# A change to a kernel

A Trainium2 kernel in Tile for eight cores. Each change is traced through the code before it is run; then its result is given, and at the end why.

## The inputs

From the reference program:

~~~python
kernel_name = 'mk_seq_preln_d1_jaxref_r4_1d669d'
~~~

The reference program's inputs, by name, type and shape, before any split over the cores:

~~~text
L0_attn_x: bfloat16 [8, 1024, 256]
L0_attn_ln_g: bfloat16 [256]
L0_attn_ln_b: bfloat16 [256]
L0_attn_W_in: bfloat16 [256, 1024]
L0_attn_conv_w: bfloat16 [512, 1, 4]
L0_attn_conv_b: bfloat16 [512]
L0_attn_W_xproj: bfloat16 [512, 96]
L0_attn_W_dt: bfloat16 [64, 512]
L0_attn_b_dt: bfloat16 [512]
L0_attn_A_log: bfloat16 [512, 16]
L0_attn_D_param: bfloat16 [512]
L0_attn_W_out: bfloat16 [512, 256]
L0_ffn_Wg: bfloat16 [256, 8]
L0_ffn_bg: bfloat16 [8]
L0_ffn_W1: bfloat16 [8, 256, 512]
L0_ffn_b1: bfloat16 [8, 512]
L0_ffn_W2: bfloat16 [8, 512, 256]
L0_ffn_b2: bfloat16 [8, 256]
L0_ffn_gamma: bfloat16 [256]
L0_ffn_beta: bfloat16 [256]
~~~

## The kernel

This version passes the check below.

~~~python
import contextlib
from concourse import mybir
from concourse.masks import make_identity
F = mybir.ActivationFunctionType
A = mybir.AluOpType
BF = mybir.dt.bfloat16
F32 = mybir.dt.float32
ET = mybir.EngineType
TCS = [256, 256, 256, 128, 128]
NCH = len(TCS)
OFF = [sum(TCS[:i]) for i in range(NCH)]
NTS = [t // 128 for t in TCS]
SPU = [512 // t for t in TCS]
UPK = [16 // k for k in SPU]
NUS = [4 * k for k in UPK]
QUICK = [False, False, False, True, True]
GU = [sum(NUS[:i]) for i in range(NCH + 1)]
NST = 16
SEQ = 1024
EPS = 1e-5
def input_shard_spec():
    return {"L0_attn_x": (("core_a", "core_b", "hbm"), None, None)}
def kernel(tc, ins, outs):
    nc = tc.nc
    V, S, P, T = nc.vector, nc.scalar, nc.gpsimd, nc.tensor
    out = outs[0]
    p = {k.replace("L0_", ""): v for k, v in ins.items()}
    x = p["attn_x"]
    events = []
    def at(t, f, *a):
        events.append((t, len(events), f, a))
    with contextlib.ExitStack() as es:
        cst = es.enter_context(tc.sbuf_pool(name="cst", bufs=1))
        sb = es.enter_context(tc.sbuf_pool(name="sb", bufs=2))
        ps = es.enter_context(tc.psum_pool(name="ps", bufs=1))
        def mm():
            return ps.tile([128, 512], F32, name="mm", tag="m", bufs=6)
        xt = cst.tile([128, 8, 256], BF, name="xt")
        xv = x[0, :, :].rearrange("(b q) d -> q b d", q=128)
        Win = cst.tile([128, 2, 1024], BF, name="Win")
        winv = p["attn_W_in"][:, :].rearrange("(k q) n -> q k n", q=128)
        rows = cst.tile([16, 128], BF, name="rows")
        cwr = sb.tile([1, 2048], BF, name="cwr", tag="dg", bufs=4)
        nk = cst.tile([128, 512], BF, name="nk")
        V.memset(nk[:], -1.0 / 256)
        nc.sync.dma_start(out=xt[:, 0:2, :], in_=xv[:, 0:2, :])
        nc.scalar.dma_start(out=Win[:, :, 0:512], in_=winv[:, :, 0:512])
        nc.sync.dma_start(out=cwr[:], in_=p["attn_conv_w"][:, :, :].rearrange("a b c -> b (a c)"))
        r0 = 0
        rowidx = {}
        for nm, ap, eng in (("g", p["attn_ln_g"], nc.sync), ("b", p["attn_ln_b"], nc.sync), ("cb", p["attn_conv_b"], nc.scalar), ("bdt", p["attn_b_dt"], nc.sync), ("D", p["attn_D_param"], nc.sync)):
            k = ap.shape[0] // 128
            eng.dma_start(out=rows[r0:r0 + k, :], in_=ap[:].rearrange("(k q) -> k q", q=128))
            rowidx[nm] = r0
            r0 += k
        nc.scalar.dma_start(out=Win[:, :, 512:], in_=winv[:, :, 512:])
        Alog = cst.tile([128, 4, NST], BF, name="Alog")
        nc.gpsimd.dma_start(out=Alog[:], in_=p["attn_A_log"][:, :].rearrange("(k q) n -> q k n", q=128))
        Wxp = cst.tile([128, 4, 96], BF, name="Wxp")
        nc.sync.dma_start(out=Wxp[:], in_=p["attn_W_xproj"][:, :].rearrange("(k q) n -> q k n", q=128))
        Wdt = cst.tile([64, 512], BF, name="Wdt")
        nc.sync.dma_start(out=Wdt[:], in_=p["attn_W_dt"][:, :])
        nc.sync.dma_start(out=xt[:, 2:8, :], in_=xv[:, 2:8, :])
        I = cst.tile([128, 128], BF, name="I")
        I2 = cst.tile([128, 128, 2], BF, name="I2")
        ones = cst.tile([1, 128], BF, name="ones")
        mhalf = cst.tile([128, 16], F32, name="mhalf")
        neg = cst.tile([128, 128], BF, name="neg")
        sel = cst.tile([32, 32], BF, name="sel")
        sel1 = cst.tile([8, 8, 128], BF, name="sel1")
        vec = cst.tile([128, 16], F32, name="vec")
        cws = sb.tile([128, 4, 512], BF, name="cws", tag="Cb", bufs=4)
        dD = cst.tile([128, 4, 128], BF, name="dD")
        Wc = [cst.tile([128, 2, 512], BF, name=f"Wc{k}") for k in range(4)]
        u = cst.tile([128, 4, SEQ], BF, name="u")
        z = cst.tile([128, 4, SEQ], BF, name="z")
        dl = cst.tile([128, 4, SEQ], BF, name="dl")
        hT = cst.tile([128, 2, 4 + SEQ], BF, name="hT")
        xr = cst.tile([128, 8, 256], BF, name="xr")
        h = cst.tile([128, 8, 256], BF, name="h")
        Bt = cst.tile([128, 8, 16], BF, name="Bt")
        Aneg = cst.tile([128, 4, NST], F32, name="Aneg")
        bs = cst.tile([128, 8, 6], F32, name="bs")
        mv = cst.tile([128, 8, 2], F32, name="mv")
        q = cst.tile([128, 2, 8], F32, name="q")
        qk = cst.tile([128, 4, 8], F32, name="qk")
        cdram = nc.dram_tensor("cdram", [NST, SEQ], BF)
        st = [dict() for _ in range(NCH)]
        W = {}
        def col(nm, i):
            return vec[:, rowidx[nm] + i:rowidx[nm] + i + 1]
        def consts0():
            V.memset(mhalf[:], -0.5)
            P.memset(neg[:], -1.0)
            V.memset(ones[:], 1.0)
            V.memset(hT[:, :, 0:4], 0.0)
            make_identity(nc, I[:])
        at(-5.0, consts0)
        def warm(n):
            pt = ps.tile([128, 512], F32, name="acc", tag="acc", bufs=1)
            for i in range(n):
                T.matmul(pt[:], lhsT=nk[:, 0:128], rhs=nk[:], start=True, stop=True)
        def vecs():
            pr = mm()
            T.matmul(pr[:, 0:16], lhsT=rows[:, :], rhs=I[:16, :16], start=True, stop=True)
            V.tensor_copy(vec[:], pr[:, 0:16])
        def cwp(k):
            pt = mm()
            T.matmul(pt[:], lhsT=ones[:], rhs=cwr[:].rearrange("o (c k) -> o k c", k=4)[:, k, :], start=True, stop=True)
            S.activation(cws[:, k, :], pt[:], F.Copy)
        def wcmul(i):
            k, kt = i // 2, i % 2
            (P if i in (3, 5) else V).tensor_tensor(Wc[k][:, kt, :], Win[:, kt, 0:512], cws[:, k, :], A.mult)
        def late_loads(after0):
            def ld(name, shape, src):
                after = W.get("after", after0)
                t = cst.tile(shape, BF, name=name)
                i = nc.sync.dma_start(out=t[:], in_=src)
                tc.add_manual_dep(i.ins, after.ins.name, mybir.DependencyInfo(mybir.DependencyClass.Sync, mybir.DependencyReason.DATA), reason="late load")
                W[name] = t
            ld("b1", [32, 128], p["ffn_b1"][:, :].rearrange("e (a f) -> (e a) f", f=128))
            ld("Wout", [128, 4, 256], p["attn_W_out"][:, :].rearrange("(k q) n -> q k n", q=128))
            ld("Wg", [128, 2, 8], p["ffn_Wg"][:, :].rearrange("(k q) n -> q k n", q=128))
            ld("b2", [8, 256], p["ffn_b2"][:, :])
            ld("gam", [128, 256], p["ffn_gamma"][:].rearrange("(a d) -> a d", a=1).broadcast_to([128, 256]))
            ld("bet", [128, 256], p["ffn_beta"][:].rearrange("(a d) -> a d", a=1).broadcast_to([128, 256]))
            ld("bg", [1, 8], p["ffn_bg"][:].rearrange("(a d) -> a d", a=1))
            ld("W1", [128, 8, 2, 512], p["ffn_W1"][:, :, :].rearrange("e (k q) f -> q e k f", q=128))
            W["ld"] = ld
        def lateconst():
            V.tensor_copy(I2[:], I[:].rearrange("q (t o) -> q t o", o=1).broadcast_to([128, 128, 2]))
            P.tensor_scalar(sel[:], I[0:32, 0:32], 1.0 / 256, None, A.mult)
            P.tensor_copy(sel1[:], I[0:8, 0:8].rearrange("q (e o) -> q e o", o=1).broadcast_to([8, 8, 128]))
        def lateconst2():
            for k in range(4):
                P.tensor_scalar(dD[:, k, :], I[:], col("D", k), None, A.mult)
        def w1fold(lo, hi):
            if lo == 0:
                cell["fold"] = mm()
                T.matmul(cell["fold"][:, 0:32], lhsT=W["b1"][:, :], rhs=sel[:], start=True, stop=False, skip_group_check=True)
            for j in range(4 * lo, 4 * hi):
                for kt in range(2):
                    T.matmul(cell["fold"][:, j:j + 1], lhsT=W["W1"][:, j // 4, kt, j % 4 * 128:(j % 4 + 1) * 128], rhs=nk[:, 0:1], start=False, stop=j == 31 and kt == 1, skip_group_check=True)
        def w1fold2():
            v = cst.tile([128, 32], BF, name="fv")
            S.activation(v[:], cell["fold"][:, 0:32], F.Copy)
            cell["fv"] = v
        def w1fold2b():
            pt = mm()
            T.matmul(pt[:32, 0:128], lhsT=cell["fv"][:], rhs=I[:], start=True, stop=True)
            cell["fold2"] = pt
        def w1fold3():
            vt = cst.tile([32, 128], BF, name="fvt")
            S.activation(vt[:], cell["fold2"][:32, 0:128], F.Copy)
            cell["vd"] = nc.dram_tensor("vdram", [32, 128], BF)
            nc.sync.dma_start(out=cell["vd"][:, :], in_=vt[:])
        def w1fold4(e):
            nc.gpsimd.dma_start(out=W["W1"][:, e, :, :], in_=cell["vd"][4 * e:4 * e + 4, :].rearrange("(p o a) f -> p o (a f)", p=1, o=1).broadcast_to([128, 2, 512]), accum_op=A.add)
        def pstat(lo, hi):
            for b in range(lo, hi):
                V.bn_stats(bs[:, b, :], xt[:, b, :])
            for b in range(lo, hi):
                V.bn_aggr(mv[:, b, :], bs[:, b, :])
            V.tensor_scalar(q[:, 0, lo:hi], mv[:, lo:hi, 1], 1.0 + EPS, EPS * EPS, A.mult, A.add)
        def ppow(lo, hi):
            P.tensor_tensor(q[:, 0, lo:hi], q[:, 0, lo:hi], mhalf[:, :hi - lo], A.pow)
        def pq1(lo, hi):
            V.tensor_scalar(q[:, 1, lo:hi], mv[:, lo:hi, 1], EPS, None, A.add)
        def pq1p(lo, hi):
            P.tensor_tensor(q[:, 1, lo:hi], q[:, 1, lo:hi], mhalf[:, :hi - lo], A.pow)
        def pq1b(lo, hi):
            V.tensor_scalar(qk[:, 1, lo:hi], q[:, 1, lo:hi], 1.0, None, A.add)
            V.scalar_tensor_tensor(qk[:, 2, lo:hi], mv[:, lo:hi, 0], -1.0, q[:, 1, lo:hi], A.mult, A.mult)
        def ph(lo, hi):
            V.scalar_tensor_tensor(qk[:, 0, lo:hi], mv[:, lo:hi, 0], -1.0, q[:, 0, lo:hi], A.mult, A.mult)
            for b in range(lo, hi):
                i = V.tensor_scalar(h[:, b, :], xt[:, b, :], q[:, 0, b:b + 1], qk[:, 0, b:b + 1], A.mult, A.add)
            return i
        def pxr(lo, hi):
            for b in range(lo, hi):
                P.tensor_scalar(xr[:, b, :], xt[:, b, :], qk[:, 1, b:b + 1], qk[:, 2, b:b + 1], A.mult, A.add)
        def phT(c, cell):
            pt = mm()
            for k in range(2):
                for b in range(2):
                    T.matmul(pt[:, k * 256 + b * 128:k * 256 + (b + 1) * 128], lhsT=h[:, 2 * c + b, k * 128:(k + 1) * 128], rhs=I[:], start=True, stop=True)
            cell["hT", c] = pt
        def phT2(c, cell):
            for k in range(2):
                if c == 0 and k == 1:
                    S.activation(hT[:, k, 4:260], cell["hT", c][:, 256:512], F.Identity, scale=col("g", k), bias=col("b", k))
                    continue
                V.tensor_scalar(hT[:, k, 4 + c * 256:260 + c * 256], cell["hT", c][:, k * 256:(k + 1) * 256], col("g", k), col("b", k), A.mult, A.add)
        def pu(c, kp, cell):
            pt = mm()
            t0 = c * 256
            for kk in range(2):
                k = 2 * kp + kk
                i = 0
                for tap in range(4):
                    for kt in range(2):
                        T.matmul(pt[:, kk * 256:(kk + 1) * 256], lhsT=Wc[tap][:, kt, k * 128:(k + 1) * 128], rhs=hT[:, kt, 1 + tap + t0:257 + tap + t0], start=i == 0, stop=i == 7)
                        i += 1
            cell["u", c, kp] = pt
        def pu2(c, kp, cell, func):
            for kk in range(2):
                k = 2 * kp + kk
                S.activation(u[:, k, c * 256:(c + 1) * 256], cell["u", c, kp][:, kk * 256:(kk + 1) * 256], func, bias=col("cb", k))
        def pz(c, kp, cell):
            pt = mm()
            for kk in range(2):
                k = 2 * kp + kk
                for kt in range(2):
                    T.matmul(pt[:, kk * 256:(kk + 1) * 256], lhsT=Win[:, kt, 512 + k * 128:512 + (k + 1) * 128], rhs=hT[:, kt, 4 + c * 256:260 + c * 256], start=kt == 0, stop=kt == 1)
            cell["z", c, kp] = pt
        def pz2(c, kp, cell, func):
            S.activation(z[:, 2 * kp:2 * kp + 2, c * 256:(c + 1) * 256], cell["z", c, kp][:].rearrange("q (k t) -> q k t", k=2), func)
        def pdbc(c, cell):
            ts = slice(c * 256, (c + 1) * 256)
            pt = mm()
            for k in range(4):
                T.matmul(pt[:96, :256], lhsT=Wxp[:, k, :], rhs=u[:, k, ts], start=k == 0, stop=k == 3)
            pb = pt[:, 256:288]
            for b in range(2):
                for k in range(4):
                    T.matmul(pb[:, b * 16:(b + 1) * 16], lhsT=u[:, k, c * 256 + b * 128:c * 256 + (b + 1) * 128], rhs=Wxp[:, k, 64:80], start=k == 0, stop=k == 3)
            cell["dbc", c], cell["pB", c] = pt, pb
        def pdbc2(c, cell):
            ts = slice(c * 256, (c + 1) * 256)
            dbc = sb.tile([96, 256], BF, name="dbc")
            V.tensor_copy(dbc[:], cell["dbc", c][:96, :256])
            V.tensor_copy(Bt[:, 2 * c:2 * c + 2, :], cell["pB", c][:, :32].rearrange("q (b n) -> q b n", n=16))
            cell["dbcs", c] = dbc
            nc.sync.dma_start(out=cdram[:, ts], in_=dbc[80:96, :])
        def pdt(c, kp, cell):
            pt = mm()
            for kk in range(2):
                k = 2 * kp + kk
                T.matmul(pt[:, kk * 256:(kk + 1) * 256], lhsT=Wdt[:, k * 128:(k + 1) * 128], rhs=cell["dbcs", c][0:64, :], start=True, stop=True)
            cell["dt", c, kp] = pt
        def pdt2(c, kp, cell, func):
            for kk in range(2):
                k = 2 * kp + kk
                S.activation(dl[:, k, c * 256:(c + 1) * 256], cell["dt", c, kp][:, kk * 256:(kk + 1) * 256], func, bias=col("bdt", k))
        def aneg():
            S.activation(Aneg[:], Alog[:], F.Exp)
        def aneg2():
            V.tensor_scalar(Aneg[:], Aneg[:], -1.0, None, A.mult)
        def q0(c):
            d = st[c]
            o, n = OFF[c], TCS[c]
            d["du"] = sb.tile([128, 4, 256], BF, name="du", bufs=1)
            d["duT"] = sb.tile([128, 2, 512], BF, name="duT")
            V.tensor_tensor(d["du"][:, :, :n], dl[:, :, o:o + n], u[:, :, o:o + n], A.mult)
        def qT(c, b):
            d = st[c]
            pt = mm()
            for k in range(4):
                T.matmul(pt[:, k * 128:(k + 1) * 128], lhsT=d["du"][:, k, b * 128:(b + 1) * 128], rhs=I[:], start=True, stop=True)
            d["pT", b] = pt
        def qT2(c, b):
            if c == 0 and b == 0:
                V.tensor_copy(st[c]["duT"][:, b, :], st[c]["pT", b][:])
            else:
                S.activation(st[c]["duT"][:, b, :], st[c]["pT", b][:], F.Copy)
        def qg(c, b, lo=0, hi=8):
            if lo == 0:
                st[c].setdefault("dg", {})[b] = sb.tile([128, 8, 128, 2], BF, name="dg", tag="dg", bufs=4)
            V.tensor_tensor(
                st[c]["dg"][b][:, lo:hi], I2[:].rearrange("q t (o l) -> q o t l", o=1).broadcast_to([128, hi - lo, 128, 2]),
                Bt[:, OFF[c] // 128 + b, 2 * lo:2 * hi].rearrange("q (h o l) -> q h o l", o=1, l=2).broadcast_to([128, hi - lo, 128, 2]), A.mult)
        def qa0(c):
            a0 = sb.tile([128, 4, NST], F32, name="a0")
            V.tensor_tensor(a0[:], Aneg[:], dl[:, :, OFF[c]:OFF[c] + 1].broadcast_to([128, 4, NST]), A.mult)
            st[c]["a0"] = a0
        def qa1(c):
            S.activation(st[c]["a0"][:], st[c]["a0"][:], F.Exp)
        def qC(c):
            n = TCS[c]
            w = 2048 // n
            st[c]["Cb"] = []
            for j in range(16 // w):
                t = sb.tile([128, 2048], BF, name="Cb", tag="Cb", bufs=4)
                W["after"] = nc.sync.dma_start(out=t[:].rearrange("q (n t) -> q n t", t=n), in_=cdram[w * j:w * j + w, OFF[c]:OFF[c] + n].rearrange("(a n) t -> a n t", a=1).broadcast_to([128, w, n]))
                st[c]["Cb"].append(t)
            if c == 0:
                W["ld"]("W2", [128, 8, 4, 256], p["ffn_W2"][:, :, :].rearrange("e (k q) f -> q e k f", q=128))
        NR = 12
        def un(c, i):
            return i // UPK[c], SPU[c] * (i % UPK[c])
        def sbegin(c):
            d = st[c]
            d["carry"] = sb.tile([128, 4, NST], BF, name="carry")
            d["yz"] = sb.tile([128, 4, 256], BF, name="yz")
            if c == 0:
                pairs = [cst.tile([128, 1024], BF, name=f"rg{i}") for i in range(NR // 2)]
                W["ring"] = [pairs[i // 2][:, i % 2 * 512:i % 2 * 512 + 512] for i in range(NR)]
                for t in pairs:
                    V.memset(t[:].rearrange("q (n t) -> q n t", n=4)[:, :, 0:1], 0.0)
                fl = [xt[:].rearrange("q b d -> q (b d)")[:, i * 1024:(i + 1) * 1024] for i in range(2)]
                fl += [w[:].rearrange("q k c -> q (k c)") for w in Wc] + [Win[:, i, :] for i in range(2)] + [hT[:, i, 0:1024] for i in range(2)]
                W["a34"] = fl + [t[:] for t in pairs]
        def sexp(c, i):
            k, n0 = un(c, i)
            n = TCS[c]
            if c == 3:
                a = W["a34"][i]
                for j in range(4):
                    S.activation(a.rearrange("q (h s t) -> q h s t", h=2, t=128)[:, :, j, 1:], dl[:, k, OFF[c]:OFF[c] + 256].rearrange("q (h t) -> q h t", t=128)[:, :, 1:], F.Exp, scale=Aneg[:, k, n0 + j:n0 + j + 1])
                return
            a = W["ring"][(GU[c] + i) % NR].rearrange("q (n t) -> q n t", t=n)
            for j in range(SPU[c]):
                S.activation(a[:, j, 1:], dl[:, k, OFF[c] + 1:OFF[c] + n], F.Exp, scale=Aneg[:, k, n0 + j:n0 + j + 1])
        def azero(i):
            V.memset(W["a34"][i].rearrange("q (s t) -> q s t", t=128)[:, :, 0:1], 0.0)
        def scorr(c, k):
            st[c]["corr", k] = sb.tile([128, NST], BF, name="corr")
            P.tensor_tensor(st[c]["corr", k][:], st[c]["a0"][:, k, :], st[c - 1]["carry"][:, k, :], A.mult)
        def sm(c, i):
            d = st[c]
            k, n0 = un(c, i)
            m = ps.tile([128, 512], F32, name="m", tag="m", bufs=6)
            for _ in range(PAD.get((c, i), 0)):
                T.matmul(m[:], lhsT=nk[:, 0:128], rhs=nk[:], start=True, stop=True)
            ops = []
            for j in range(SPU[c]):
                for b in range(NTS[c]):
                    n = n0 + j
                    ops.append((j * TCS[c] + b * 128, 128, d["duT"][:, b, k * 128:(k + 1) * 128], d["dg"][b][:, n // 2, :, n % 2]))
                if c > 0:
                    ops.append((j * TCS[c], 1, I[:], d["corr", k][:, n0 + j:n0 + j + 1]))
            for jj, (o, wd, lt, rh) in enumerate(ops):
                T.matmul(m[:, o:o + wd], lhsT=lt, rhs=rh, start=jj == 0, stop=jj == len(ops) - 1, skip_group_check=True)
            d["m", i] = m
        def sscan(c, i):
            d = st[c]
            if i % 4 == 0:
                d["s", i // 4] = sb.tile([128, 4, 512], BF, name="s", bufs=3)
            if c < 3:
                V.tensor_tensor_scan(d["s", i // 4][:, i % 4, :], W["ring"][(GU[c] + i) % NR], d["m", i][:], 0.0, A.mult, A.add)
            else:
                V.tensor_tensor_scan(d["s", i // 4][:, i % 4, :], W["a34"][i][:, (c - 3) * 512:(c - 2) * 512], d["m", i][:], 0.0, A.mult, A.add)
        def sr(c, i):
            d = st[c]
            k, n0 = un(c, i)
            n = TCS[c]
            r = sb.tile([128, 512], BF, name="r", bufs=6)
            eng = V if (c == NCH - 1 and i in (11, 13, 15)) else P
            o = n0 * n % 2048
            eng.tensor_tensor(r[:], d["s", i // 4][:, i % 4, :], d["Cb"][n0 * n // 2048][:, o:o + 512], A.mult)
            d["r", i] = r
            if i % 4 == 3 and c + 1 < NCH:
                lo = SPU[c] * (i // 4 * 4 % UPK[c])
                P.tensor_copy(d["carry"][:, k, lo:lo + 4 * SPU[c]], d["s", i // 4][:].rearrange("q a (n t) -> q (a n) t", t=n)[:, :, n - 1])
        def sy(c, i):
            d = st[c]
            k, n0 = un(c, i)
            n, g = TCS[c], SPU[c]
            if i % 16 == 0:
                d["y"] = ps.tile([128, 512], F32, name="y", tag="y", bufs=1)
                for e in range(g):
                    T.matmul(d["y"][:, e * n:(e + 1) * n], lhsT=dD[:, k + e, :], rhs=u[:, k + e, OFF[c]:OFF[c] + n], start=e == 0, stop=False, skip_group_check=True)
            for j in range(g):
                T.matmul(d["y"][:, (k % g) * n:(k % g + 1) * n], lhsT=I[:], rhs=d["r", i][:, j * n:(j + 1) * n], start=False, stop=i % 16 == 15 and j == g - 1, skip_group_check=True)
        def syz(c, kp):
            d = st[c]
            n, g = TCS[c], SPU[c]
            V.tensor_tensor(d["yz"][:, g * kp:g * kp + g, :n], d["y"][:].rearrange("q (k t) -> q k t", k=g), z[:, g * kp:g * kp + g, OFF[c]:OFF[c] + n], A.mult)
        def ln_stats(c, src):
            d = st[c]
            NT, n = NTS[c], TCS[c]
            b_ = sb.tile([128, 2, 6], F32, name="bst2")
            m_ = sb.tile([128, 2, 2], F32, name="mv2")
            d["lq"] = sb.tile([128, 2, 2], F32, name="lq")
            d["lm"] = m_
            for b in range(NT):
                V.bn_stats(b_[:, b, :], src(b))
            for b in range(NT):
                V.bn_aggr(m_[:, b, :], b_[:, b, :])
            V.tensor_scalar(d["lq"][:, 0, :NT], m_[:, :NT, 1], EPS, None, A.add)
        def ln_pow(c):
            d = st[c]
            NT, n = NTS[c], TCS[c]
            P.tensor_tensor(d["lq"][:, 0, :NT], d["lq"][:, 0, :NT], mhalf[:, :NT], A.pow)
        def ln_nb(c):
            d = st[c]
            NT, n = NTS[c], TCS[c]
            V.scalar_tensor_tensor(d["lq"][:, 1, :NT], d["lm"][:, :NT, 0], -1.0, d["lq"][:, 0, :NT], A.mult, A.mult)
        def m1(c):
            d = st[c]
            NT, n = NTS[c], TCS[c]
            pt = mm()
            for b in range(NT):
                o = pt[:, b * 256:(b + 1) * 256]
                for k in range(4):
                    T.matmul(o, lhsT=d["yz"][:, k, b * 128:(b + 1) * 128], rhs=W["Wout"][:, k, :], start=k == 0, stop=False)
                T.matmul(o, lhsT=I[:], rhs=xr[:, OFF[c] // 128 + b, :], start=False, stop=True)
            d["p1"] = pt
        def m1b(c):
            d = st[c]
            NT, n = NTS[c], TCS[c]
            d["x2"] = sb.tile([128, 2, 256], F32, name="x2", bufs=1)
            S.activation(d["x2"][:].rearrange("q b d -> q (b d)")[:, :NT * 256], d["p1"][:, :NT * 256], F.Copy)
        def m2(c):
            d = st[c]
            NT, n = NTS[c], TCS[c]
            d["xf"] = sb.tile([128, 2, 256], BF, name="xf")
            d["x2b"] = sb.tile([128, 2, 256], BF, name="x2b")
            for b in range(NT):
                if c < NCH - 1:
                    S.activation(d["xf"][:, b, :], d["x2"][:, b, :], F.Identity, scale=d["lq"][:, 0, b:b + 1], bias=d["lq"][:, 1, b:b + 1])
                else:
                    V.tensor_scalar(d["xf"][:, b, :], d["x2"][:, b, :], d["lq"][:, 0, b:b + 1], d["lq"][:, 1, b:b + 1], A.mult, A.add)
        def m2b(c):
            d = st[c]
            NT, n = NTS[c], TCS[c]
            P.tensor_tensor(d["x2b"][:, :NT], d["x2"][:, :NT], W["bet"][:].rearrange("q (o d) -> q o d", o=1).broadcast_to([128, NT, 256]), A.add)
        def m3(c):
            d = st[c]
            NT, n = NTS[c], TCS[c]
            pt = mm()
            for k in range(2):
                for b in range(NT):
                    T.matmul(pt[:, k * n + b * 128:k * n + (b + 1) * 128], lhsT=d["xf"][:, b, k * 128:(k + 1) * 128], rhs=I[:], start=True, stop=True)
            d["p3"] = pt
        def m3b(c):
            d = st[c]
            NT, n = NTS[c], TCS[c]
            d["xfp"] = sb.tile([128, 2, 256], BF, name="xfp")[:, :, :n]
            S.activation(d["xfp"], d["p3"][:, :2 * n].rearrange("q (k t) -> q k t", k=2), F.Copy, bias=1.0)
        def m4(c):
            d = st[c]
            NT, n = NTS[c], TCS[c]
            pt = mm()
            for b in range(NT):
                for k in range(2):
                    T.matmul(pt[:, b * 8:b * 8 + 8], lhsT=d["xfp"][:, k, b * 128:(b + 1) * 128], rhs=W["Wg"][:, k, :], start=k == 0, stop=False)
                    T.matmul(pt[:, b * 8:b * 8 + 8], lhsT=neg[:], rhs=W["Wg"][:, k, :], start=False, stop=False)
                T.matmul(pt[:, b * 8:b * 8 + 8], lhsT=ones[:], rhs=W["bg"][:], start=False, stop=True)
            d["p4"] = pt
        def m4b(c):
            d = st[c]
            NT, n = NTS[c], TCS[c]
            nt = NT
            lg = sb.tile([128, 2, 8], F32, name="lg")[:, :nt]
            top = sb.tile([128, 2, 8], F32, name="top")[:, :nt]
            d["lg"], d["top"] = lg, top
            d["ex"] = sb.tile([128, 2, 8], F32, name="ex")[:, :nt]
            V.tensor_copy(lg, d["p4"][:, :nt * 8].rearrange("q (b e) -> q b e", e=8))
            for b in range(nt):
                V.max(top[:, b, :], lg[:, b, :])
            V.tensor_tensor(d["ex"], lg, top[:, :, 0:1].broadcast_to([128, nt, 8]), A.subtract)
        def m4e(c):
            d = st[c]
            S.activation(d["ex"], d["ex"], F.Exp)
        def m4c(c):
            d = st[c]
            NT, n = NTS[c], TCS[c]
            nt = NT
            w = sb.tile([128, 2, 8], F32, name="w")[:, :nt]
            sm_ = sb.tile([128, 2, 1], F32, name="sm")[:, :nt]
            d["wb"] = sb.tile([128, 2, 8], BF, name="wb")[:, :nt]
            V.tensor_tensor(w, d["lg"], d["top"][:, :, 1:2].broadcast_to([128, nt, 8]), A.is_ge)
            V.tensor_tensor(w, w, d["ex"], A.mult)
            V.reduce_sum(sm_, w, axis=mybir.AxisListType.X)
            V.reciprocal(sm_, sm_[:])
            V.tensor_tensor(d["wb"], w, sm_.broadcast_to([128, nt, 8]), A.mult)
        def m5(c):
            d = st[c]
            NT, n = NTS[c], TCS[c]
            pw = mm()
            for b in range(NT):
                T.matmul(pw[:8, b * 128:(b + 1) * 128], lhsT=d["wb"][:, b, :], rhs=I[:], start=True, stop=True)
            d["pw"] = pw
        def m5b(c):
            d = st[c]
            NT, n = NTS[c], TCS[c]
            d["wT"] = sb.tile([8, 256], BF, name="wT")[:, :n]
            V.tensor_copy(d["wT"], d["pw"][:8, :n])
        def m5c(c):
            d = st[c]
            n = TCS[c]
            dr = nc.dram_tensor(f"wdram{c}", [8, n], BF)
            nc.sync.dma_start(out=dr[:, :], in_=d["wT"])
            d["wB"] = sb.tile([128, 8, 256], BF, name="wB", bufs=1)[:, :, :n]
            nc.sync.dma_start(out=d["wB"], in_=dr[:, :].rearrange("(o e) t -> o e t", o=1).broadcast_to([128, 8, n]))
        def m6(c):
            d = st[c]
            NT, n = NTS[c], TCS[c]
            tag = "acc" if c < NCH - 1 else "y"
            d["acc"] = ps.tile([128, 512], F32, name=tag, tag=tag, bufs=1)
            for b in range(NT):
                o = d["acc"][:, b * 256:(b + 1) * 256]
                T.matmul(o, lhsT=d["wT"][:, b * 128:(b + 1) * 128], rhs=W["b2"][:], start=b == 0, stop=False, skip_group_check=True)
                T.matmul(o, lhsT=I[:], rhs=d["xf"][:, b, :], start=False, stop=False, skip_group_check=True)
        def wsel(c, e):
            n, g = TCS[c], SPU[c]
            pt = mm()
            for j in range(g):
                T.matmul(pt[:, j * n:(j + 1) * n], lhsT=sel1[:, e + j, :], rhs=st[c]["wT"], start=True, stop=True)
                st[c]["ws", e + j] = pt[:, j * n:(j + 1) * n]
            st[c]["wp", e] = pt
        def wselb(c, e):
            n, g = TCS[c], SPU[c]
            if e == 0:
                st[c]["wB"] = sb.tile([128, 8, 256], BF, name="wB", bufs=1)[:, :, :n]
            S.activation(st[c]["wB"][:, e:e + g, :], st[c]["wp", e][:].rearrange("q (j t) -> q j t", t=n), F.Copy)
        def mxe(c, e):
            d = st[c]
            n = TCS[c]
            xe = sb.tile([128, 2, 256], BF, name="xe", bufs=3)
            src = d["ws", e] if c == NCH - 1 else d["wB"][:, e, :]
            V.tensor_tensor(xe[:, :, :n], d["xfp"], src.rearrange("q (a t) -> q a t", a=1).broadcast_to([128, 2, n]), A.mult)
            d["xe", e] = xe
        def mw1(c, e, fp):
            d = st[c]
            n, g = TCS[c], SPU[c]
            pt = mm() if c < NCH - 1 or e % 2 else ps.tile([128, 512], F32, name="m", tag="m", bufs=6)
            for ff in range(g):
                fi = g * fp + ff
                for kt in range(2):
                    T.matmul(pt[:, ff * n:(ff + 1) * n], lhsT=W["W1"][:, e, kt, fi * 128:(fi + 1) * 128], rhs=d["xe", e][:, kt, :n], start=kt == 0, stop=kt == 1)
            d["ph", e, fp] = pt
        def mrelu(c, e, fp):
            d = st[c]
            hh = sb.tile([128, 512], BF, name="hh", bufs=4)
            if (c == NCH - 1 and e % 2):
                V.tensor_scalar(hh[:], d["ph", e, fp][:], 0.0, None, A.max)
            else:
                S.activation(hh[:], d["ph", e, fp][:], F.Relu)
            d["hh", e, fp] = hh
        def mw2(c, e, fp):
            d = st[c]
            n, g = TCS[c], SPU[c]
            last = e == 7 and fp == 4 // g - 1
            for b in range(NTS[c]):
                for ff in range(g):
                    T.matmul(d["acc"][:, b * 256:(b + 1) * 256], lhsT=d["hh", e, fp][:, ff * n + b * 128:ff * n + (b + 1) * 128], rhs=W["W2"][:, e, g * fp + ff, :], start=False, stop=last and b == NTS[c] - 1 and ff == g - 1, skip_group_check=True)
        def m9(c):
            d = st[c]
            NT, n = NTS[c], TCS[c]
            o = sb.tile([128, 2, 256], BF, name="o")
            d["o"] = o
            for b in range(NT):
                if c < NCH - 1:
                    S.activation(o[:, b, :], d["acc"][:, b * 256:(b + 1) * 256], F.Identity, scale=d["lq"][:, 0, b:b + 1], bias=d["lq"][:, 1, b:b + 1])
                else:
                    V.tensor_scalar(o[:, b, :], d["acc"][:, b * 256:(b + 1) * 256], d["lq"][:, 0, b:b + 1], d["lq"][:, 1, b:b + 1], A.mult, A.add)
        def m10(c):
            d = st[c]
            NT, n = NTS[c], TCS[c]
            o = d["o"]
            E = P if c < NCH - 1 else V
            E.tensor_tensor(o[:, :NT], o[:, :NT], W["gam"][:].rearrange("q (o d) -> q o d", o=1).broadcast_to([128, NT, 256]), A.mult)
            E.tensor_tensor(o[:, :NT], o[:, :NT], d["x2b"][:, :NT], A.add)
        def gather(c):
            d = st[c]
            NT, n = NTS[c], TCS[c]
            if c == NCH - 1:
                ev = h[:]
            else:
                ev = sb.tile([128, 4096], BF, name="ev", bufs=1)[:, :8 * NT * 256].rearrange("q (r f) -> q r f", r=8)
            with tc.collective(replica_groups=[list(range(8))], shared_outs=[ev], sems=1) as cc:
                (recv,) = cc.sems
                cc.remote_dma_broadcast_einops(ev, d["o"][:].rearrange("q b d -> q (b d)")[:, :NT * 256], remote_sem=recv, repeat="R p f -> S p R f")
                cc.wait_inc(recv, 16, acquire=[ev])
            for b in range(NT):
                for hf in range(2 if c == NCH - 1 else 1):
                    w = 8 if c < NCH - 1 else 4
                    (nc.scalar if hf else nc.sync).dma_start(
                        out=out[hf * w:hf * w + w, OFF[c] + b * 128:OFF[c] + (b + 1) * 128, :].rearrange("r q d -> q r d"), in_=ev[:, hf * w:hf * w + w, b * 256:(b + 1) * 256])
        cell = {}
        PAD = {}
        at(-4.9, warm, 6)
        for k in range(4):
            at(-4.8 + .01 * k, cwp, k)
        at(-4.6, pstat, 0, 2)
        def phf():
            late_loads(ph(0, 2))
        at(-4.55, ppow, 0, 2)
        at(-4.5, phf)
        at(-4.45, phT, 0, cell)
        for i, tw in enumerate((-4.44, -4.43, -4.42, -4.41, -4.2, -4.2, -4.19, -4.18)):
            at(tw, wcmul, i)
        at(-4.4, vecs)
        at(-4.3, phT2, 0, cell)
        at(-4.25, warm, 4)
        at(-4.0, aneg)
        at(-3.99, lateconst)
        at(-3.98, aneg2)
        at(-3.9, pstat, 2, 8)
        at(-3.89, ppow, 2, 8)
        at(-3.88, pq1, 0, 8)
        at(-3.87, pq1p, 0, 8)
        at(-3.86, lateconst2)
        at(-3.75, ph, 2, 8)
        at(-3.74, pq1b, 0, 8)
        for kp in range(2):
            at(-3.8 + .2 * kp, pu, 0, kp, cell)
            at(-3.7 + .2 * kp, pu2, 0, kp, cell, F.Silu)
        at(-3.2, pdbc, 0, cell)
        at(-3.15, pdbc2, 0, cell)
        at(-3.12, warm, 6)
        for kp in range(2):
            at(-3.1 + .1 * kp, pdt, 0, kp, cell)
            at(-3.05 + .1 * kp, pdt2, 0, kp, cell, F.Softplus)
        at(-2.9, warm, 8)
        at(-2.9, qC, 0)
        at(-2.8, qg, 0, 0, 0, 8)
        at(-2.8, qg, 0, 1, 0, 3)
        at(-2.7, q0, 0)
        for b in range(2):
            at(-2.2 + .02 * b, qT, 0, b)
            at(-2.15 + .02 * b, qT2, 0, b)
        at(-2.14, sexp, 0, 0)
        at(-2.3, sbegin, 0)
        tasks = {}
        X = {'corr': -38.417, 'exp': 17.143, 'e3s': 0.541, 'e3': -46.922, 'sm': 9.209, 'sr': 34.715, 'sy': 1.321, 'syz': -30.399, 'P1': 2.439, 'P2': 32.703, 'P3': 49.193, 'Q': 21.234, 'fold': 19.969, 'fold4': 156.646, 'fold4s': 10.381, 'M': [4.32, -3.81, 2.22, 10.18, -27.11], 'span': [7.73, 7.81, 4.66, 7.4, 2.85], 'te': [11.54, 31.78, 10.39, 29.45, 74.02], 'xe': 35.631, 'mw2': 1.932, 't2': 54.216, 'w': 0.002, 'xr': 66.627, 'xrs': 74.493}
        def key(f, a):
            return (f.__name__,) + tuple(v for v in a if isinstance(v, int))
        def task(pr, eng, dur, f, *a, deps=(), acq=(), rel=(), lat=0.0, fset=None, lock=None, k=None):
            k = k or key(f, a)
            assert k not in tasks, k
            tasks[k] = dict(pr=pr, eng=eng, dur=dur, f=f, a=a, deps=[d for d in deps if d], acq=acq, rel=rel, lat=lat, fset=fset, lock=lock)
        free = dict(m=6, mlead=4, s=3, r=6, y=1, acc=1, hh=4, xe=3, wB=1, x2=1, du=0, duT=1, dg=1, corr=2, Cb=1, a0=2)
        U = 1.5
        TT = [U * GU[c] for c in range(NCH + 1)]
        GRP = [0, 1, 2, 3, 3]
        def unit(g):
            c = max(j for j in range(NCH) if GU[j] <= g)
            return c, g - GU[c]
        for c in range(NCH):
            T0, g, n = TT[c], GRP[c], NUS[c]
            for k in range(4):
                if c > 0:
                    last = UPK[c] * (k + 1) - 1
                    pk = [("sr", c - 1, i) for i in range(UPK[c - 1] * k, UPK[c - 1] * (k + 1)) if i % 4 == 3]
                    task(T0 + U * (UPK[c] * k - X["corr"]), "Pool", .15, scorr, c, k, deps=[("qa1", c)] + pk, acq=["corr"], rel=["a0"] if k == 3 else ())
            for i in range(n):
                t = T0 + U * i
                k = i // UPK[c]
                if c < 3 and c + i:
                    gu = GU[c] + i - NR
                    task(t - X["exp"], "ACT", .8, sexp, c, i, fset="exp", deps=[("pdt2", g, k // 2) if g else None, ("sscan",) + unit(gu) if gu >= 0 else None])
                elif c == 3:
                    dp = [("pxr", 7, 8)] if i < 2 else [("pz", 3, 1), ("pu", 3, 1)] if i < 10 else [("sscan", 2, 21 + 2 * (i - 10)), ("sscan", 2, 20 + 2 * (i - 10))]
                    task(T0 + X["e3s"] * i - X["e3"], "ACT", 1.6, sexp, c, i, fset="exp", deps=dp + [("pdt2", 3, 0), ("pdt2", 3, 1)])
                    task(t - 6, "DVE", .08, azero, i, deps=dp)
                task(t - X["sm"], "PE", .36, sm, c, i, acq=["m", "mlead"], rel=["corr"] if c and i % UPK[c] == UPK[c] - 1 else (), deps=([("qT2", c, b) for b in range(NTS[c])] if c else []) + [("qg", c, b) + ((3, 8) if c == 0 and b else ()) for b in range(NTS[c]) if c or (b == 1 and i % 8 > 2)] + [("scorr", c, k) if c else None])
                if i == n - 1:
                    tasks["sm", c, i]["rel"] = list(tasks["sm", c, i]["rel"]) + ["duT"] + ["dg"]
                task(t, "DVE", 1.12, sscan, c, i, deps=[("sexp", min(c, 3), i), ("sm", c, i), ("azero", i) if c >= 3 else None], acq=["s"] if i % 4 == 0 else (), rel=["m", "mlead"])
                onv = (c == NCH - 1 and i in (11, 13, 15))
                task(t + X["sr"], "DVE" if onv else "Pool", .35 if onv else 1.11 + (.3 if i % 4 == 3 else 0), sr, c, i, deps=[("sscan", c, i), ("qC", c)] + [("sr", c, j) for j in (i - 1, i - 2, i - 3) if i % 4 == 3], acq=["r"], rel=(["s"] if i % 4 == 3 else []) + (["Cb"] if i == n - 1 else []))
                task(t + X["sy"], "PE", .3 + (.35 if i % 16 == 0 else 0), sy, c, i, deps=[("sr", c, i), ("sy", c, i - 1) if i else None], acq=["y"] if i % 16 == 0 else (), rel=["r"])
                if i % 16 == 15:
                    task(t + X["syz"], "DVE", .6, syz, c, i // 16, deps=[("sy", c, i), ("pz2", g, 0), ("pz2", g, 1)], rel=["y"])
        def timeP(c, t):
            task(t, "PE", .35, phT, c, cell, acq=["m"])
            task(t + 1.2, "DVE", .92, phT2, c, cell, deps=[("phT", c)], rel=["m"])
            for kp in range(2):
                task(t + 2.6 + 2.4 * kp, "PE", 2.3, pu, c, kp, cell, deps=[("phT2", c), ("phT2", c - 1) if c > 1 else None], acq=["m"])
                task(t + 6.0 + .01 * kp, "ACT", .72, pu2, c, kp, cell, F.Silu, deps=[("pu", c, 0), ("pu", c, 1), ("pz", c, 0)], rel=["m"], fset="silu", lock=("silu", c))
                task(t + 5.0 + 1.4 * kp, "PE", .57, pz, c, kp, cell, deps=[("phT2", c)], acq=["m"])
                task(t + 6.2 + .2 * kp, "ACT", .5, pz2, c, kp, cell, F.Silu, deps=[("pz", c, kp)], rel=["m"], fset="silu", lock=("silu", c))
            task(t + 7.3, "PE", .75, pdbc, c, cell, deps=[("pu2", c, 0), ("pu2", c, 1)], acq=["m"])
            task(t + 7.5, "DVE", .45, pdbc2, c, cell, deps=[("pdbc", c)], rel=["m"])
            for kp in range(2):
                task(t + 7.7 + .5 * kp, "PE", .32, pdt, c, kp, cell, deps=[("pdbc2", c)], acq=["m"])
                task(t + 8.5 + .01 * kp, "ACT", .72, pdt2, c, kp, cell, F.Softplus, deps=[("pdt", c, 0), ("pdt", c, 1)], rel=["m"], fset="softplus", lock=("sp", c))
        def timeQ(c):
            g, T0 = GRP[c], TT[c] - X["Q"]
            task(T0 - 40, "SP", 0, qC, c, deps=[("pdbc2", g)], acq=["Cb"], lat=7.0)
            task(T0 - 12, "DVE", .6 if NTS[c] == 2 else .34, q0, c, deps=[("pdt2", g, 0), ("pdt2", g, 1)], acq=["du", "duT"])
            for b in range(NTS[c]):
                task(T0 - 11.5, "PE", .3, qT, c, b, deps=[("q0", c)], acq=["m"], rel=["du"] if b == NTS[c] - 1 else ())
                task(T0 - 11, "ACT", .48, qT2, c, b, deps=[("qT", c, b)], rel=["m"])
                task(T0 - 11 + 3 * b, "DVE", 1.14, qg, c, b, deps=[("pdbc2", g)], acq=["dg"] if b == 0 else ())
            task(T0 - 10.0, "DVE", .14, qa0, c, deps=[("pdt2", g, 0), ("pdt2", g, 1)], acq=["a0"])
            task(T0 - 9.5, "ACT", .2, qa1, c, deps=[("qa0", c)], fset="exp")
        task(0.0, "DVE", .8, qg, 0, 1, 3, 8)
        for kp in range(2):
            task(9.0, "PE", .57, pz, 0, kp, cell, acq=["m"])
            task(9.5, "ACT", .5, pz2, 0, kp, cell, F.Silu, deps=[("pz", 0, kp)], rel=["m"], fset="silu", lock=("silu", 1))
        timeP(1, X["P1"])
        timeP(2, X["P2"])
        timeP(3, X["P3"])
        for c in range(1, NCH):
            timeQ(c)
        for b in range(8):
            task(X["xr"] + X["xrs"] * b, "Pool", .6, pxr, b, b + 1)
        for j in range(8):
            task(X["fold"] + j, "PE", .5, w1fold, j, j + 1, acq=["m"] if j == 0 else (), deps=[("w1fold", j - 1, j) if j else ("at", 20)])
        task(34, "ACT", .13, w1fold2, deps=[("w1fold", 7, 8)], rel=["m"])
        task(34, "PE", .1, w1fold2b, deps=[("w1fold2",)], acq=["m"])
        task(34, "ACT", .2, w1fold3, deps=[("w1fold2b",)], rel=["m"], lat=2.5)
        for e in range(8):
            task(X["fold4"] + X["fold4s"] * e, "Pool", 1.0, w1fold4, e, deps=[("w1fold3",)], lat=4.0)
        def timeM(c):
            last = c == NCH - 1
            t = TT[c + 1] + X["M"][c]
            NT = NTS[c]
            two = NT == 2
            task(t, "PE", .7 * NT, m1, c, deps=[("syz", c, j) for j in range(NUS[c] // 16)] + [("pxr", OFF[c] // 128 + b, OFF[c] // 128 + b + 1) for b in range(NT)], acq=["m"])
            task(t, "ACT", .27 * NT, m1b, c, deps=[("m1", c), ("ln_stats", c) if last else None], rel=["m"], acq=["x2"])
            src = "p1" if last else "x2"
            def lnx():
                ln_stats(c, lambda b: st[c]["p1"][:, b * 256:(b + 1) * 256] if last else st[c]["x2"][:, b, :])
            task(t, "DVE", .45 * NT + .15, lnx, deps=[("m1", c) if last else ("m1b", c)], k=("ln_stats", c))
            task(t, "Pool", .68, ln_pow, c, deps=[("ln_stats", c)])
            task(t, "DVE", .1, ln_nb, c, deps=[("ln_pow", c)])
            task(t, "DVE" if last else "ACT", .4 * NT, m2, c, deps=[("ln_nb", c), ("m1b", c)])
            task(t, "Pool", .6 * NT, m2b, c, deps=[("m2", c)], rel=["x2"])
            task(t, "PE", .16 * NT, m3, c, deps=[("m2", c)], acq=["m"])
            task(t, "ACT", .25 * NT, m3b, c, deps=[("m3", c)], rel=["m"])
            task(t, "PE", .15 * NT, m4, c, deps=[("m3b", c)], acq=["m"])
            task(t, "DVE", .6, m4b, c, deps=[("m4", c)], rel=["m"])
            task(t, "ACT", .11, m4e, c, deps=[("m4b", c)], fset="exp")
            task(t, "DVE", .8, m4c, c, deps=[("m4e", c)])
            task(t, "PE", .1 * NT, m5, c, deps=[("m4c", c)], acq=["m"])
            task(t, "DVE", .2 + .08 * NT, m5b, c, deps=[("m5", c)], rel=["m"])
            task(t + .2, "PE", .3 * NT, m6, c, deps=[("m5b", c)], acq=["y" if last else "acc"])
            if not QUICK[c]:
                task(t + .2, "SP", 0, m5c, c, deps=[("m5b", c)], acq=["wB"], lat=7.5)
            g = SPU[c]
            span = X["span"][c]
            for e in range(8):
                s_ = t + X["te"][c] + span * e
                if e % g == 0 and QUICK[c]:
                    task(t + .1 * e, "PE", .3, wsel, c, e, deps=[("m5b", c)], acq=["m"] + (["wB"] if e == 0 and not last else []))
                    if not last:
                        task(t + .1 * e, "ACT", .48, wselb, c, e, deps=[("wsel", c, e), ("wselb", c, e - g) if e else None], rel=["m"])
                task(s_ - X["xe"], "DVE", .34, mxe, c, e, deps=[("wsel" if last else "wselb", c, e // g * g) if QUICK[c] else ("m5c", c), ("m3b", c), ("mxe", c, e - 1) if e else None], acq=["xe"], rel=(["m"] if last and e % g == g - 1 else []) + (["wB"] if e == 7 and not last else []))
                nf = 4 // g
                for fp in range(nf):
                    pv = ("mw1", c, e, fp - 1) if fp else ("mw1", c, e - 1, nf - 1) if e else None
                    task(s_, "PE", .6, mw1, c, e, fp, deps=[("mxe", c, e), ("w1fold4", e), pv], acq=["m"], rel=["xe"] if fp == nf - 1 else ())
                    v = last and e % 2
                    task(s_, "DVE" if v else "ACT", .6 if v else .48, mrelu, c, e, fp, deps=[("mw1", c, e, fp)], acq=["hh"], rel=["m"])
                    pv = ("mw2", c, e, fp - 1) if fp else ("mw2", c, e - 1, nf - 1) if e else None
                    task(s_ + X["mw2"], "PE", .57, mw2, c, e, fp, deps=[("mrelu", c, e, fp), ("m6", c), pv], rel=["hh"])
            def lna():
                ln_stats(c, lambda b: st[c]["acc"][:, b * 256:(b + 1) * 256])
            def lnap():
                ln_pow(c)
            def lnan():
                ln_nb(c)
            t2 = t + X["t2"]
            task(t2, "DVE", .45 * NT + .15, lna, deps=[("mw2", c, 7, 4 // g - 1), ("m2", c)], k=("lna", c))
            task(t2, "Pool", .68, lnap, deps=[("lna", c)], k=("lnap", c))
            task(t2, "DVE", .1, lnan, deps=[("lnap", c)], k=("lnan", c))
            task(t2, "DVE" if last else "ACT", .45 * NT, m9, c, deps=[("lnan", c)], rel=["y" if last else "acc"])
            task(t2, "DVE" if last else "Pool", .4 * NT if last else 1.15 * NT, m10, c, deps=[("m9", c), ("m2b", c)])
            task(t2 + (0 if last else 6), "Pool", .1, gather, c, deps=[("m10", c), ("gather", c - 1) if c else None], lat=4.0)
        for c in range(NCH):
            timeM(c)
        done = {("at", 20): 20.0, ("qC", 0): 6.5, ("sexp", 0, 0): 2.4}
        avail = dict(ACT=2.8, DVE=2.4, PE=2.9, Pool=0.0, SP=0.0)
        fset, lock = "exp", None
        locks = {}
        for k, v in tasks.items():
            if v["lock"]:
                locks.setdefault(v["lock"], set()).add(k)
            for d in v["deps"]:
                assert d in tasks or d in done, (k, d)
        pools = {r: [0.0] * n for r, n in free.items()}
        pools["du"] = [0.0]
        order = []
        succ = {}
        need = {}
        cand = {}
        for k, v in tasks.items():
            ds = [d for d in v["deps"] if d not in done]
            need[k] = len(set(ds))
            for d in set(ds):
                succ.setdefault(d, []).append(k)
            if not ds:
                cand[k] = max([0.0] + [done[d] for d in v["deps"]])
        while cand:
            best = None
            for k, ready in cand.items():
                v = tasks[k]
                if v["eng"] == "ACT" and lock and v["lock"] != lock and (v["fset"] or v["lock"]):
                    continue
                ready = max(ready, avail[v["eng"]])
                ok = True
                for r in v["acq"]:
                    if not pools[r]:
                        ok = False
                        break
                    ready = max(ready, min(pools[r]))
                if not ok:
                    continue
                c_ = ready + X["w"] * v["pr"]
                if best is None or c_ < best[0]:
                    best = (c_, k, ready)
            assert best, sorted(cand)[:30]
            k, ready0 = best[1], best[2]
            v = tasks[k]
            dur = v["dur"]
            if v["eng"] == "ACT" and v["fset"] and v["fset"] != fset:
                dur += 1.28
                fset = v["fset"]
            for r in v["acq"]:
                pools[r].remove(min(pools[r]))
            end = ready0 + dur
            avail[v["eng"]] = end
            done[k] = end + .22 + v["lat"]
            for r in v["rel"]:
                pools[r].append(end + .2)
            if v["lock"]:
                lock = v["lock"]
                locks[lock].discard(k)
                if not locks[lock]:
                    lock = None
            del cand[k]
            for d in succ.get(k, ()):
                need[d] -= 1
                if not need[d]:
                    cand[d] = max(done[x] for x in tasks[d]["deps"])
            order.append((ready0, len(order), v["f"], v["a"], k))
        assert len(order) == len(tasks)
        pe = sorted((s, done[k] - .22 - tasks[k]["lat"], k) for s, _, _, _, k in order if tasks[k]["eng"] == "PE")
        prev = 0.0
        for j, (s, e, k) in enumerate(pe):
            if k[0] == "sm":
                busy = min(sum(max(0.0, min(b, x + 3.4) - max(a, x)) for a, b, _ in pe) for x in (s - 3.4, s - 1.7, s))
                gap = s - prev
                if busy < 2.4 and gap > .25:
                    PAD[k[1:]] = min(5, int(gap / .23))
            prev = e
        events.sort(key=lambda e: e[:2])
        order.sort(key=lambda e: e[:2])
        with tc.manual_schedule(engines={ET.Activation, ET.DVE, ET.PE, ET.Pool}):
            for _, _, f, a in events:
                f(*a)
            for _, _, f, a, k in order:
                if k[0] == "qa0" or k[:3] == ("sexp", 0, 0):
                    pass
                if k[0] == "qa0":
                    sbegin(k[1])
                f(*a)
~~~

## The check

Each version is built for the chip and then run in the instruction-level simulator with its race detector on. The run must end, and the outputs must be finite and agree with the reference within bounds. A version can fail by a data race, a semaphore race, a deadlock, NaN or inf, wrong values, a read of memory that it has not written, or a refusal by the build. The simulator fills memory that was never written with NaN and refuses most reads of bytes that still belong to an earlier tile. Tile gives a tile its slot at its first write; tiles of one tag take their slots in the order in which the code first writes them, while other ready work may be reordered; a deadlock over slots is found when the kernel is built.

## Change 1, to the kernel above

~~~diff
--- before.py
+++ after.py
@@ -615,7 +615,7 @@
         at(-2.14, sexp, 0, 0)
         at(-2.3, sbegin, 0)
         tasks = {}
-        X = {'corr': -38.417, 'exp': 17.143, 'e3s': 0.541, 'e3': -46.922, 'sm': 9.209, 'sr': 34.715, 'sy': 1.321, 'syz': -30.399, 'P1': 2.439, 'P2': 32.703, 'P3': 49.193, 'Q': 21.234, 'fold': 19.969, 'fold4': 156.646, 'fold4s': 10.381, 'M': [4.32, -3.81, 2.22, 10.18, -27.11], 'span': [7.73, 7.81, 4.66, 7.4, 2.85], 'te': [11.54, 31.78, 10.39, 29.45, 74.02], 'xe': 35.631, 'mw2': 1.932, 't2': 54.216, 'w': 0.002, 'xr': 66.627, 'xrs': 74.493}
+        X = {'corr': 39.656, 'exp': 18.165, 'e3s': 9.134, 'e3': -94.87, 'sm': 9.863, 'sr': 21.846, 'sy': 0.432, 'syz': 0.541, 'P1': 2.134, 'P2': 35.847, 'P3': 47.444, 'Q': 17.395, 'fold': 39.716, 'fold4': 29.47, 'fold4s': 18.922, 'M': [-1.39, -10.7, -0.65, 0.97, -50.22], 'span': [7.82, 7.18, 4.7, 9.98, 6.23], 'te': [17.82, 47.42, 15.03, 58.79, 128.26], 'xe': 51.601, 'mw2': 4.104, 't2': -1.319, 'w': 0.002, 'xr': -79.046, 'xrs': -87.047}
         def key(f, a):
             return (f.__name__,) + tuple(v for v in a if isinstance(v, int))
         def task(pr, eng, dur, f, *a, deps=(), acq=(), rel=(), lat=0.0, fset=None, lock=None, k=None):
~~~

### Trace

1. The diff is a single hunk replacing the dictionary `X`. Most of its numbers feed the `pr` argument of `task(...)`. No tile, bank, tag, `bufs`, shape, dependency list or semaphore is edited. Entries that move far: `corr`, `e3`, `fold4`, `M`, `te`, `t2`, and `xr`/`xrs`, which go from 66.627/74.493 to -79.046/-87.047.

2. How `pr` acts: `c_ = ready + X["w"] * v["pr"]` picks the lowest candidate, and `order.sort` emits by start time `ready0`. Emission runs under `tc.manual_schedule` for ACT, DVE, PE and Pool, so emission order is the program order from which hazards are derived. A producer/consumer or overwrite relation between tasks is therefore safe only if `deps` or the `acq`/`rel` tokens order it. The question is whether any relation rested on priority alone.

3. Resource names (`m`, `s`, `r`, `corr`, `dg`, and so on) are still acquired and released as before. `corr` at 39.656 makes `scorr` earlier, but it depends on `("qa1", c)` and the `sr` carries, and `k` still rises with `pr`. `scorr(c, k)` reads the `carry` of chunk c - 1, which the `sr` tasks it depends on have written, so `carry` exists. No cycle follows from these lines; the full greedy run over six `m` slots is too long to replay by hand.

4. `fold4` falls to 29.47. `w1fold4` has `deps=[("w1fold3",)]`, and `mw1` has `("w1fold4", e)`, so reads of W1 for the fold come before the accumulating DMA, and the expert matmuls after it. `t2` at -1.319 moves `lna`, which still depends on `("mw2", c, 7, ...)` and `("m2", c)`. Both close on named dependencies.

5. `e3`: `pr` of `sexp(3, i)` is 144 + 94.87 + 9.134i. It needs `("pdt2", 3, 0)` and `("pdt2", 3, 1)`, so it starts late. Its buffers `a34` are aliases: entries 0 and 1 are `xt[:]` flattened, 1024 elements each, meaning blocks 0-3 and 4-7. The readers of `xt` still in the task list are `pxr(b, b+1)`.

6. The guard for those two entries is `dp = [("pxr", 7, 8)] if i < 2`. It names only the last block. Does it imply blocks 0-6? Formerly `pr` rose with b, so block 7 came last. Now `pr` = -79.046 - 87.047b: block 7 has -688.4, block 0 has -79.0. The order is reversed, and block 7 is first. The guard no longer covers the other seven.

7. Pool timeline: `avail["Pool"]` = 0, the `pxr` tasks have no deps, and each lasts .6. Starts: block 7 at 0, 6 at .6, 5 at 1.2, 4 at 1.8, 3 at 2.4, 2 at 3.0, 1 at 3.6, 0 at 4.2. Competing Pool work is not ready before then: `sr` and `scorr` wait for the first scan, which ends near 4.6, and `w1fold4` for the fold chain, which starts from `("at", 20)`.

8. Can anything overwrite `xt` before 4.2? `sexp(3, ...)` cannot, by step 5. But `task(t - 6, "DVE", .08, azero, i, deps=dp)` has only `dp`. Its dependency is done at .6 + .22 = .82, and its `pr` is 138, a weight of .276. DVE opens at 2.4: `qg(0,1,3,8)` scores 2.4 against 2.676 for `azero(0)`, so `qg` runs until 3.2.

9. Next DVE choice: `sscan(0,0)` waits for `sm(0,0)`. PE opens at 2.9; `sm(0,0)` has the lowest PE score (`pr` -9.863), ends at 3.26 and is done at 3.48. So `sscan` scores 3.48. `azero(0)` scores 3.2 + .276 = 3.476. No other DVE task but `azero(1)`, which scores 3.479, is ready that early: `phT2(1)` needs a later `phT`. `azero(0)` wins and starts at 3.2.
`azero(1)` then scores 3.28 + .279 = 3.559 and loses to `sscan`, which holds DVE until 4.6; it touches blocks 4-7, whose `pxr` were issued by 1.8, so it does no harm.

10. Effect: `azero(0)` executes `V.memset(... [:, :, 0:1], 0.0)` with t=128, zeroing columns 0 and 128 of xt blocks 0-3. Emission at 3.2 precedes `pxr(1)` at 3.6 and `pxr(0)` at 4.2. Those read zeros there, so `xr`, which is x times (1 + rstd) minus mean·rstd, loses its x term in two columns for 256 tokens. `m1` adds `xr` as the residual, and it goes into normalization, gating and `x2b`. The memory is written and its order is tracked, so there is no race, NaN or stale-tile refusal.

11. Weighing: the schedule arithmetic is deterministic, though the 3.476/3.48 margin is narrow. The errors are of the size of the input itself, in columns 0 and 128 of tokens 0-255, and they spread through the norms and possibly expert choice. A deadlock elsewhere is possible but unsupported by any step. Forecast: finite outputs that disagree with the reference.

Verdict before the run: it gives wrong values (chance of passing: 7 in 100).

### Result

The version deadlocked.

~~~text
concourse.bass_interp.DeadlockException: Deadlock detected!
Tile x2b_3814 (needed by I-3824, InstTensorTensor from kernel.py::417) is waiting for a slot of tag 'x2b' (without tag= or offset=, a tile's tag is its name) of pool 'sb' (bufs=2); all of that tag's slots are held by x2b_2964, x2b_3425.
If the tiles on a line above must be live at the same time, raise bufs= for their tag or give some of them another tag.
Core 0, ins I-3845, InstTensorTensor from kernel.py::384 deadlocked waiting for instruction I-3824, InstTensorTensor from kernel.py::417 to start in instruction I-3845
Core 0, ins I-3867, InstTensorScalarPtr from kernel.py::388 deadlocked waiting for instruction I-3845, InstTensorTensor from kernel.py::384 to complete in instruction I-3867
Core 0, ins I-3878, InstTensorTensor from kernel.py::513 deadlocked waiting for instruction I-3867, InstTensorScalarPtr from kernel.py::388 to start in instruction I-3878
Core 0, ins I-3881, InstActivation from kernel.py::546 deadlocked waiting for instruction I-3845, InstTensorTensor from kernel.py::384 to complete in instruction I-3881
Core 0, ins I-3881, InstActivation from kernel.py::546 deadlocked waiting for instruction I-3867, InstTensorScalarPtr from kernel.py::388 to complete in instruction I-3881
Core 0, ins I-3882, InstActivation from kernel.py::546 deadlocked waiting for instruction I-3867, InstTensorScalarPtr from kernel.py::388 to complete in instruction I-3882
Core 0, ins I-3882, InstActivation from kernel.py::546 deadlocked waiting for instruction I-3845, InstTensorTensor from kernel.py::384 to complete in instruction I-3882
Core 0, ins I-3882, InstActivation from kernel.py::546 deadlocked waiting for instruction I-3881, InstActivation from kernel.py::546 to start in instruction I-3882
Core 0, ins I-3886, InstTensorTensor from kernel.py::463 deadlocked waiting for instruction I-3878, InstTensorTensor from kernel.py::513 to start in instruction I-3886
[cut]
~~~

## Trying a fix

The message says `m2b`'s `x2b_3814` (I-3824) waits while `x2b_2964` and `x2b_3425` hold both slots. Behind it on Pool stands `ln_pow` (I-3845); `ln_nb` (I-3867) and two `m9` activations (I-3881, I-3882) need that, and `m10` releases an `x2b` only after `m9`. So a third chunk's `m2b` is emitted before the oldest holder's `m10`. `free` has no `x2b`; only priorities kept them apart. The new `M`, `te` and `t2` likely moved them; the cut list names no chunk. Two tokens, taken at `m1` and returned at `m10`, bound the tails in flight. Taken there, they also cover `lq`, `mv2`, `xf`, `xfp` and `wT`, which a token at `m2b` would not. Steps 6 to 10 found another priority-only order, `azero` against `pxr`: all eight become dependencies.

~~~diff
--- before.py
+++ after.py
@@ -623,5 +623,5 @@
             assert k not in tasks, k
             tasks[k] = dict(pr=pr, eng=eng, dur=dur, f=f, a=a, deps=[d for d in deps if d], acq=acq, rel=rel, lat=lat, fset=fset, lock=lock)
-        free = dict(m=6, mlead=4, s=3, r=6, y=1, acc=1, hh=4, xe=3, wB=1, x2=1, du=0, duT=1, dg=1, corr=2, Cb=1, a0=2)
+        free = dict(m=6, mlead=4, s=3, r=6, y=1, acc=1, hh=4, xe=3, wB=1, x2=1, x2b=2, du=0, duT=1, dg=1, corr=2, Cb=1, a0=2)
         U = 1.5
         TT = [U * GU[c] for c in range(NCH + 1)]
@@ -644,5 +644,5 @@
                     task(t - X["exp"], "ACT", .8, sexp, c, i, fset="exp", deps=[("pdt2", g, k // 2) if g else None, ("sscan",) + unit(gu) if gu >= 0 else None])
                 elif c == 3:
-                    dp = [("pxr", 7, 8)] if i < 2 else [("pz", 3, 1), ("pu", 3, 1)] if i < 10 else [("sscan", 2, 21 + 2 * (i - 10)), ("sscan", 2, 20 + 2 * (i - 10))]
+                    dp = [("pxr", b, b + 1) for b in range(8)] if i < 2 else [("pz", 3, 1), ("pu", 3, 1)] if i < 10 else [("sscan", 2, 21 + 2 * (i - 10)), ("sscan", 2, 20 + 2 * (i - 10))]
                     task(T0 + X["e3s"] * i - X["e3"], "ACT", 1.6, sexp, c, i, fset="exp", deps=dp + [("pdt2", 3, 0), ("pdt2", 3, 1)])
                     task(t - 6, "DVE", .08, azero, i, deps=dp)
@@ -702,5 +702,5 @@
             NT = NTS[c]
             two = NT == 2
-            task(t, "PE", .7 * NT, m1, c, deps=[("syz", c, j) for j in range(NUS[c] // 16)] + [("pxr", OFF[c] // 128 + b, OFF[c] // 128 + b + 1) for b in range(NT)], acq=["m"])
+            task(t, "PE", .7 * NT, m1, c, deps=[("syz", c, j) for j in range(NUS[c] // 16)] + [("pxr", OFF[c] // 128 + b, OFF[c] // 128 + b + 1) for b in range(NT)], acq=["m", "x2b"])
             task(t, "ACT", .27 * NT, m1b, c, deps=[("m1", c), ("ln_stats", c) if last else None], rel=["m"], acq=["x2"])
             src = "p1" if last else "x2"
@@ -751,5 +751,5 @@
             task(t2, "DVE", .1, lnan, deps=[("lnap", c)], k=("lnan", c))
             task(t2, "DVE" if last else "ACT", .45 * NT, m9, c, deps=[("lnan", c)], rel=["y" if last else "acc"])
-            task(t2, "DVE" if last else "Pool", .4 * NT if last else 1.15 * NT, m10, c, deps=[("m9", c), ("m2b", c)])
+            task(t2, "DVE" if last else "Pool", .4 * NT if last else 1.15 * NT, m10, c, deps=[("m9", c), ("m2b", c)], rel=["x2b"])
             task(t2 + (0 if last else 6), "Pool", .1, gather, c, deps=[("m10", c), ("gather", c - 1) if c else None], lat=4.0)
         for c in range(NCH):
~~~

With two tokens, `m1` of a third chunk is emitted after `m10` of an earlier one, so at most two `x2b` tiles are live and the Pool queue no longer blocks itself. Both `xt` halves are overwritten only after every `pxr`. No memory is added. A waiting `m1` holds no token, so the new wait closes no cycle. The risk is that the reordered greedy list exposes another unguarded tile, such as `o` or `yz`, or an exhausted `hh` pool. Chance of passing: 77 in 100.

The patched version passed the check.

The pass confirms that the patched version builds and gives right values; it was not run on a chip. It does not show that either the tokens or the `pxr` dependencies alone suffice, nor that `azero` had given wrong values. The patch cures the deadlock with more order than `x2b` needs: a third chunk's `m1` to `m2` no longer overlap an earlier tail before its `m10`. The tags `o` and `yz` still have no entry in `free`.

## Why change 1 failed

The deciding rule starts from the check's terms: a tile gets its slot at its first write, and tiles of one tag are first written in code order; under `tc.manual_schedule` a first write that finds no slot also holds back everything emitted behind it on its engine, here the chain to the `m10` that would free one. With no token for the tag in `free`, only the emission order that the old priorities gave protected these lines.

The aliased `xt` needs the same care: Tile orders accesses as the code emits them, so a `memset` emitted ahead of a reader that `deps` omits is kept ahead of it and destroys the value without a race.

On a chip. The build stops while the instructions are being ordered, so no program exists and nothing reaches a chip.

The trace in hindsight. Step 3 went wrong: "Resource names ... are still acquired and released as before ... No cycle follows from these lines." It tested names present in `free` and never asked which `sb` tags are missing from it. Comparing `free` with the `sb.tile` calls shows the gap. Replaying the greedy loop, long but deterministic, would settle the order.

Step 4 closed `t2` on named dependencies, which guard data order but not slots; step 11's "unsupported by any step" inherits that gap.

Steps 5 to 10 reach a second fault in the emission order by a margin of 0.004. No run showed it, since the build stops first, and the patched version adds the missing `pxr` dependencies in the same patch.

To carry over. When only the priorities of a hand scheduler change, list every rotating tile tag that its resource table leaves out, and check that no later first write can be emitted ahead of the read chain that frees its slot, where that chain then waits behind it on the same in-order engine or through a cycle over several. Named data dependencies bound slots only where they put the freeing reads ahead of the later first write, and a dependency on the reader that used to come last does not cover the others.
